# A change to a kernel

A Trainium2 kernel in raw Bass. Each change is traced through the code before it is run; then its result is given, and at the end why.

## The inputs

The reference program's inputs, by name, type and shape:

~~~text
x: float32 [2, 1024, 2048]
ctx_4096: float32 [2, 2048, 2048]
g_xattn: float32 [1]
g_ffn: float32 [1]
L0_xattn_x1_scale: float32 [1]
L0_xattn_x1_zp: float32 [1]
L0_xattn_x2_scale: float32 [1]
L0_xattn_x2_zp: float32 [1]
L0_ffn_A: float32 [4, 16, 2048]
L0_ffn_B: float32 [4, 2048, 16]
L0_ffn_Wr: float32 [4, 2048]
~~~

## The kernel

This version passes the check below. Parts that the changes do not touch are left out, as marked.

~~~python
from contextlib import ExitStack
import concourse.bass as bass
import concourse.mybir as mybir
ALU = mybir.AluOpType
ACT = mybir.ActivationFunctionType
AX = mybir.AxisListType
F32 = mybir.dt.float32
F32R = mybir.dt.float32r
BF16 = mybir.dt.bfloat16
F16 = mybir.dt.float16
I32 = mybir.dt.int32
P = 128
BANK = 512
HALF = 1024
ROUND = 1.5 * 2.0 ** 23
QMAX = 255.0
EPS = 1e-5
LORA_SCALE = 4.0
STAGES = 4
def build(nc, x, ctx_in, g_xattn, g_ffn, s1, z1, s2, z2, lora_a, lora_b, router, out):
    B, M, D = x.shape
    K, N = ctx_in.shape[1:]
    E, R, _ = lora_a.shape
    ER = E * R
    J = ER + E
    KT, NB = K // P, N // BANK
    TILES = B * M // P
    PER_B = M // P
    HALVES = 2 * KT
    Q = HALVES // PER_B
    HK = HALF // P
# ... lines 32 to 35 left out
    with ExitStack() as stack:
        def sb(name, shape, dt):
            return stack.enter_context(nc.sbuf_tensor(name, shape, dt))
        def sem(name):
            return stack.enter_context(nc.semaphore(name))
        q2 = sb("q2", [P, B, KT, N], F16)
        ctx_stage = sb("ctx_stage", [P, STAGES, HALF], F32)
        xt = sb("xt", [P, 2, D], F32)
        x1 = sb("x1", [P, 2, D], F32)
        q1T = sb("q1T", [P, 2, KT, P], F16)
        lora_bT = sb("lora_bT", [P, N], F32R)
        a_parts = sb("a_parts", [P, KT, 3, J], BF16)
# ... lines 48 to 54 left out
        ident_f = sb("ident_f", [P, P], F32)
# ... lines 56 to 69 left out
        par = small(6)
# ... lines 71 to 79 left out
        gain = small(2)
# ... lines 81 to 92 left out
        before = small(E, E)
# ... lines 94 to 106 left out
        def bank(name):
            return stack.enter_context(nc.psum_tensor(name, [P, BANK], F32))
        ps_main = [bank("ps_main0"), bank("ps_main1")]
        ps_turn = [bank("ps_turn0"), bank("ps_turn1")]
        ps_mid = bank("ps_mid")
        ps_gate = bank("ps_gate")
        ps_delta = [bank("ps_delta0"), bank("ps_delta1")]
        par_loaded, a_loaded, b_loaded = sem("par_loaded"), sem("a_loaded"), sem("b_loaded")
        x_loaded = [sem("x_loaded0"), sem("x_loaded1")]
        ctx_loaded = [sem(f"ctx_loaded{q}") for q in range(STAGES)]
        out_stored = [sem(f"out_stored{n}") for n in range(NB)]
        ident_zero, ident_ready, masks_ready = sem("ident_zero"), sem("ident_ready"), sem("masks_ready")
        par_step, consts_ready, tanh_done = sem("par_step"), sem("consts_ready"), sem("tanh_done")
        a_turned, a_split, a_step = sem("a_turned"), sem("a_split"), sem("a_step")
        b_spread, b_turned, b_split, b_step = sem("b_spread"), sem("b_turned"), sem("b_split"), sem("b_step")
        ctx_scaled, ctx_rounded = sem("ctx_scaled"), sem("ctx_rounded")
        ctx_even, ctx_odd = sem("ctx_even"), sem("ctx_odd")
        ctx2_coded = sem("ctx2_coded")
# ... lines 125 to 127 left out
        q1_turned, q1T_ready = sem("q1_turned"), sem("q1T_ready")
        main_done, x1_ready = sem("main_done"), sem("x1_ready")
# ... lines 130 to 140 left out
        def upto(b, i, per, extra):
            return per * b + extra + (i * (2 * per) if not isinstance(i, int) else 0)
        def wait(eng, s, b, i, per, extra):
            if isinstance(i, int) and per * b + extra <= 0:
                return
            eng.wait_ge(s, upto(b, i, per, extra))
        def wait_half(eng, s, b, i, n, unit=16):
            eng.wait_ge(s, unit * (b // 2 + n) + (i * unit if not isinstance(i, int) else 0))
        def slots(eng, body):
            for b in range(3):
                body(b, 0)
            with eng.Fori(0, (PER_B - 4) // 2) as i:
                body(3, i)
                body(4, i)
            body(PER_B - 1, 0)
            with eng.Fori(0, (PER_B - 2) // 2) as i:
                body(PER_B, i)
                body(PER_B + 1, i)
            body(TILES - 2, 0)
            body(TILES - 1, 0)
        def batch(b):
            return 0 if b < PER_B else 1
        def cols(n):
            return slice(n * BANK, (n + 1) * BANK)
        def half(h):
            return slice(h * HALF, (h + 1) * HALF)
        def as16(ps, dt):
            return ps[:, :].bitcast(dt)
        a_raw = x1[:, 0, :]
        b_raw = x1[:, 1, 0:HALF].rearrange("p (e c r) -> p e c r", e=E, r=R)
        b_twice = x1[:, 1, HALF:D].rearrange("p (c d e r) -> p c d e r", d=2, e=E, r=R)
        b_flat = x1[:, 1, HALF:D].rearrange("p (c j) -> p c j", j=P)
        b_cols = lora_bT[:, :].rearrange("q (p c) -> q c p", c=KT)
        NC8 = HALF // P
        @block.sync
        def _(sp):
            for n, v in enumerate((s1, s2, z1, z2, g_xattn, g_ffn)):
                sp.dma_start(par[:, n:n + 1], v.unsqueeze(0).to_broadcast([P, 1])).then_inc(par_loaded, 16)
            def load_x(b, i):
                if b >= 2:
                    wait(sp, x1_ready, b, i, NB, -NB)
                rows = bass.ts(b, P) if isinstance(i, int) else bass.ts(i * 2 + b, P)
                sp.dma_start(xt[:, b % 2, :], x_rows[rows, :]).then_inc(x_loaded[b % 2], 16)
            def load_ctx(row, h, q):
                sp.dma_start(ctx_stage[:, q, :], ctx_rows[row, half(h)]).then_inc(ctx_loaded[q], 16)
            load_x(0, 0)
            for j in range(HALVES):
                if j >= STAGES:
                    sp.wait_ge(ctx_even if j % 2 == 0 else ctx_odd, (j - STAGES) // 2 + 1)
                load_ctx(bass.ts(j // 2, P), j % 2, j % STAGES)
                if j == 3:
                    sp.dma_start(a_raw[0:ER, :], lora_a.rearrange("e r f -> (e r) f")).then_inc(a_loaded, 16)
                    sp.dma_start(a_raw[ER:J, :], router).then_inc(a_loaded, 16)
                    sp.dma_start(x1[:, 1, 0:HALF].rearrange("p (e c) -> p e c", e=E),
                                 lora_b.rearrange("e (p c) r -> p e (c r)", c=KT)).then_inc(b_loaded, 16)
            def slot(b, i):
                if b < TILES - 1:
                    load_x(b + 1, i)
                if b < PER_B:
                    for q in range(Q):
                        if b == 0:
                            sp.wait_ge(ctx_even if q % 2 == 0 else ctx_odd, (HALVES - Q) // 2 + q // 2 + 1)
                        wait(sp, ctx2_coded, b, i, Q, q + 1 - Q)
                        row = (HALVES + Q * b + q) // 2
                        rows = bass.ts(row, P) if isinstance(i, int) else bass.ts(i * Q + row, P)
                        load_ctx(rows, q % 2, q)
                if b >= 2:
                    store_out(b - 2, i, (2, 3))
                if b >= 1:
                    store_out(b - 1, i, (0, 1))
            def store_out(b, i, banks):
                rows = bass.ts(b, P) if isinstance(i, int) else bass.ts(i * 2 + b, P)
                for n in banks:
                    wait(sp, out_ready, b, i, NB, n + 1)
                    sp.dma_start(out_rows[rows, cols(n)], x1[:, b % 2, cols(n)]).then_inc(out_stored[n], 16)
            slots(sp, slot)
            store_out(TILES - 2, 0, (2, 3))
            store_out(TILES - 1, 0, range(NB))
            for n in range(NB):
                sp.wait_ge(out_stored[n], 16 * TILES)
        @block.gpsimd
        def _(pool):
            nc.gpsimd.memset(ident_h[:, :], 0.0).then_inc(ident_zero, 1)
            nc.gpsimd.memset(ident_f[:, :], 0.0).then_inc(ident_zero, 1)
            nc.gpsimd.memset(before[:, :, :], 1.0).then_inc(ident_zero, 1)
            nc.gpsimd.memset(half_neg[:, :], -0.5).then_inc(masks_ready, 1)
            pool.wait_ge(ident_zero, 3)
            for m in (ident_h, ident_f):
                nc.gpsimd.affine_select(out=m[:, :], in_=m[:, :], compare_op=ALU.not_equal, fill=1.0, base=0,
                                        pattern=[[-1, P]], channel_multiplier=1).then_inc(ident_ready, 1)
            nc.gpsimd.affine_select(out=before[:, :, :], in_=before[:, :, :], compare_op=ALU.is_gt, fill=0.0, base=0,
                                    pattern=[[1, E], [-1, E]], channel_multiplier=0).then_inc(masks_ready, 1)
            pool.wait_ge(masks_ready, 2)
            pool.wait_ge(consts_ready, 1)
            def power_x(b, i):
                wait(pool, x_var_ready, b, i, 1, 1)
                nc.gpsimd.tensor_tensor(x_rstd[:, :], x_var[:, :], half_neg[:, :], ALU.pow).then_inc(x_rstd_ready, 1)
            def power_h(b, i):
                wait(pool, h_var_ready, b, i, 1, 1)
                nc.gpsimd.tensor_tensor(h_rstd[:, :], h_var[:, :], half_neg[:, :], ALU.pow).then_inc(h_rstd_ready, 1)
            def code_x(b, i, h):
                wait(pool, x_rounded, b, i, 2, h + 1)
                wait(pool, q1_turned, b, i, 2, h)
                pool.sem_inc(pool_waited, 1)
                nc.gpsimd.tensor_scalar(q1[:, :], w1[:, :], neg_centre[:, 0:1], 1.0, ALU.add, ALU.mult).then_inc(x_coded, 1)
            def low_part(b, i, h):
                wait(pool, h2_ready, b, i, 2, h + 1)
                wait(pool, h_hi_ready, b, i, 2, h + 1)
                wait(pool, lo_turned, b, i, 2, h - 1)
                nc.gpsimd.tensor_tensor(h_lo[:, h, :], h2[:, :], h_hi[:, h, :], ALU.subtract).then_inc(h_lo_ready, 1)
            for j in range(1, HALVES, 2):
                pool.wait_ge(ctx_rounded, j + 1)
                nc.gpsimd.tensor_scalar(q2[:, 0, j // 2, half(1)], ctx_stage[:, j % STAGES, :], neg_centre[:, 1:2], 1.0,
                                        ALU.add, ALU.mult).then_inc(ctx_odd, 1)
                if j == 9:
                    power_x(0, 0)
                if j == 11:
                    code_x(0, 0, 0)
                if j == 13:
                    code_x(0, 0, 1)
            def slot(b, i):
                if b >= 1:
                    power_h(b - 1, i)
                if b < TILES - 1:
                    power_x(b + 1, i)
                if b >= 1:
                    low_part(b - 1, i, 0)
                    low_part(b - 1, i, 1)
                for h in range(2):
                    if b < TILES - 1:
                        code_x(b + 1, i, h)
            slots(pool, slot)
            power_h(TILES - 1, 0)
            for h in range(2):
                low_part(TILES - 1, 0, h)
        @block.scalar
        def _(act):
            act.wait_ge(par_loaded, 96)
            nc.scalar.activation(gates_raw[:, :], par[:, 4:6], ACT.Tanh).then_inc(tanh_done, 1)
            act.wait_ge(consts_ready, 1)
            def scale_ctx(b, i, q, n):
                wait(act, ctx_loaded[q], b, i, 16, 16 * n)
                nc.scalar.activation(ctx_stage[:, q, :], ctx_stage[:, q, :], ACT.Relu,
                                     bias=par[:, 3:4], scale=inv_s[:, 1:2]).then_inc(ctx_scaled, 1)
            def scale_x(b, i, h):
                wait(act, q_scale_ready, b, i, 1, 1)
                wait(act, x_coded, b, i, 2, h)
                nc.scalar.activation(w1[:, :], xt[:, b % 2, half(h)], ACT.Relu,
                                     bias=q_scale[:, 1:2], scale=q_scale[:, 0:1]).then_inc(x_scaled, 1)
            def copy_q1T(b, i, h):
                wait(act, q1_turned, b, i, 2, h + 1)
                nc.scalar.copy(q1T[:, b % 2, h * HK:(h + 1) * HK, :],
                               as16(ps_turn[h], F16).rearrange("p (k m) -> p k m", m=P)).then_inc(q1T_ready, 1)
            def high_part(b, i, h):
                wait(act, h_bias_ready, b, i, 1, 1)
                wait(act, hi_turned, b, i, 2, h - 1)
                nc.scalar.activation(h_hi[:, h, :], x1[:, b % 2, half(h)], ACT.Identity,
                                     bias=h_bias[:, :], scale=h_rstd[:, :]).then_inc(h_hi_ready, 1)
            def normal_half(b, i, h):
                wait(act, h_lo_ready, b, i, 2, h)
                nc.scalar.activation(h2[:, :], x1[:, b % 2, half(h)], ACT.Identity,
                                     bias=h_bias[:, :], scale=h_rstd[:, :]).then_inc(h2_ready, 1)
            def copy_hiT(b, i, h):
                wait(act, hi_turned, b, i, 2, h + 1)
                wait(act, lo_used, b, i, 2, h - 1)
                nc.scalar.copy(hT[:, h, :, :],
                               as16(ps_turn[h], F16).rearrange("p (k m) -> p k m", m=P)).then_inc(hiT_ready, 1)
            def gate_exp(b, i):
                wait(act, shifted_ready, b, i, 1, 1)
                nc.scalar.activation(expd[:, :], shifted[:, :], ACT.Exp).then_inc(exp_done, 1)
            for j in range(HALVES):
                scale_ctx(0, 0, j % STAGES, j // STAGES + 1)
                if j == 12:
                    scale_x(0, 0, 0)
                if j == 15:
                    scale_x(0, 0, 1)
                if j in (20, 21):
                    copy_q1T(0, 0, j - 20)
            def slot(b, i):
                def ctx_half(q):
                    if b < PER_B:
                        scale_ctx(b, i, q, HALVES // STAGES + 1)
                ctx_half(0)
                if b >= 1:
                    high_part(b - 1, i, 0)
                    normal_half(b - 1, i, 0)
                    high_part(b - 1, i, 1)
                ctx_half(1)
                if b >= 1:
                    normal_half(b - 1, i, 1)
                    copy_hiT(b - 1, i, 0)
                    copy_hiT(b - 1, i, 1)
                for h in range(2):
                    if b < TILES - 1:
                        scale_x(b + 1, i, h)
                    ctx_half(2 + h)
                if b < TILES - 1:
                    copy_q1T(b + 1, i, 0)
                    copy_q1T(b + 1, i, 1)
                if b >= 1:
                    gate_exp(b - 1, i)
            slots(act, slot)
            t = TILES - 1
            high_part(t, 0, 0)
            normal_half(t, 0, 0)
# ... lines 346 to 350 left out
        @block.tensor
        def _(pe):
            flag = pe.alloc_register("rest_flag_reg")
            pe.wait_ge(ident_ready, 2)
            pe.wait_ge(a_loaded, 32)
            for g in range(KT // 4):
                if g >= 2:
                    pe.wait_ge(a_split, g - 1)
                for k in range(4 * g, 4 * g + 4):
                    c = (k % 4) * J
                    mm = pe.transpose(ps_main[g % 2][:, c:c + J], a_raw[0:J, k * P:(k + 1) * P], ident_f[0:J, 0:J])
                mm.then_inc(a_turned, 1)
            pe.wait_ge(consts_ready, 1)
            pe.reg_load(flag, rest_any[0:1, 0:1])
            def turn_q1(b, i, h):
                wait(pe, x_coded, b, i, 2, h + 1)
                wait(pe, loT_ready, b, i, 2, h - 3)
                for k in range(HK):
                    mm = pe.transpose(as16(ps_turn[h], F16)[:, k * P:(k + 1) * P], q1[:, k * P:(k + 1) * P], ident_h[:, :])
                mm.then_inc(q1_turned, 1)
            def rests(b, n, acc):
                r1 = [rest_part[:, c, 0:1].to_broadcast([P, P]) for c in range(3)]
                r2 = [rest_part[:, c, 1:2].to_broadcast([P, BANK]) for c in range(3)]
                for k in range(KT):
                    for c in range(3):
                        pe.matmul(acc[:, :], r1[c], q2[:, batch(b), k, cols(n)], start=False, stop=False)
                        pe.matmul(acc[:, :], q1T[:, b % 2, k, :], r2[c], start=False, stop=False)
                        for c2 in range(3):
                            pe.matmul(acc[:, :], r1[c], r2[c2], start=False, stop=False)
            def main(b, i, n):
                acc = ps_main[n % 2]
                wait(pe, q1T_ready, b, i, 2, 2)
                wait(pe, x1_ready, b, i, NB, n - 1)
                if b == 0:
                    pe.wait_ge(a_split, KT // 4)
                for k in range(KT):
                    if b == 0 and n == 0:
                        pe.wait_ge(ctx_even, k + 1)
                        pe.wait_ge(ctx_odd, k + 1)
                    if b == PER_B and n == 0 and k == 0:
                        pe.wait_ge(ctx2_coded, HALVES)
                    if k == KT - 1:
                        with pe.If_ne(flag, 0):
                            rests(b, n, acc)
                    mm = pe.matmul(acc[:, :], q1T[:, b % 2, k, :], q2[:, batch(b), k, cols(n)],
                                   start=(k == 0), stop=(k == KT - 1))
                mm.then_inc(main_done, 1)
            def turn_h(b, i, h, src, ready, turned, free, per, extra):
                wait(pe, ready, b, i, 2, h + 1)
                wait(pe, free, b, i, per, extra)
                for k in range(HK):
                    mm = pe.transpose(as16(ps_turn[h], F16)[:, k * P:(k + 1) * P], src[:, h, k * P:(k + 1) * P], ident_h[:, :])
                mm.then_inc(turned, 1)
            def turn_hi(b, i, h):
                if b == TILES - 1:
# ... lines 406 to 408 left out
            def turn_lo(b, i, h):
                turn_h(b, i, h, h_lo, h_lo_ready, lo_turned, hiT_ready, 2, 1 + h)
            def mid_hi(b, i, h):
                wait(pe, hiT_ready, b, i, 2, h + 1)
                if h == 0:
                    wait(pe, mids_read, b, i, 1, 0)
                for k in range(HK):
                    kk = h * HK + k
                    mm = pe.matmul(ps_mid[:, 0:3 * J], hT[:, h, k, :], a_parts[:, kk, :, :].rearrange("p c j -> p (c j)"),
                                   start=(kk == 0), stop=False)
                mm.then_inc(hi_used, 1)
            def mid_lo(b, i, h):
                wait(pe, loT_ready, b, i, 2, h + 1)
                for k in range(HK):
                    kk = h * HK + k
                    mm = pe.matmul(ps_mid[:, J:3 * J], hT[:, h, k, :], a_parts[:, kk, 0:2, :].rearrange("p c j -> p (c j)"),
                                   start=False, stop=(kk == KT - 1))
                mm.then_inc(lo_used, 1)
                if h == 1:
                    mm_last = mm
                return mm
            def turn_gate(b, i):
                wait(pe, gated_ready, b, i, 1, 1)
                wait(pe, gT_ready, b, i, 1, 0)
                pe.transpose(ps_gate[:, 0:P], gated[:, :, :, :].rearrange("p d e r -> p (d e r)"),
                             ident_f[:, :]).then_inc(gate_turned, 1)
            def delta(b, i, n):
                acc = ps_delta[n % 2]
                wait(pe, gT_ready, b, i, 1, 1)
                wait(pe, out_ready, b, i, NB, n - 1)
                if b == 0:
                    pe.wait_ge(b_split, KT // 4)
                pe.matmul(acc[:, :], gT_hi[:, :], lora_bT[:, cols(n)], start=True, stop=False)
                pe.matmul(acc[:, :], gT_lo[:, :], lora_bT[:, cols(n)], start=False, stop=True).then_inc(delta_done, 1)
            turn_q1(0, 0, 0)
            turn_q1(0, 0, 1)
            for g in range(KT // 4):
                pe.wait_ge(b_spread, g // 2 + 1)
                if g >= 2:
                    pe.wait_ge(b_split, g - 1)
                for c in range(4 * g, 4 * g + 4):
                    mm = pe.transpose(ps_delta[g % 2][:, (c % 4) * P:(c % 4 + 1) * P], b_flat[:, c % NC8, :], ident_f[:, :])
                mm.then_inc(b_turned, 1)
            def slot(b, i):
                main(b, i, 0)
                if b >= 2:
                    delta(b - 2, i, 2)
                    delta(b - 2, i, 3)
                main(b, i, 1)
                if b >= 1:
                    turn_hi(b - 1, i, 0)
                    turn_hi(b - 1, i, 1)
                main(b, i, 2)
                if b >= 1:
                    mid_hi(b - 1, i, 0)
                    mid_hi(b - 1, i, 1)
                    turn_lo(b - 1, i, 0)
                    turn_lo(b - 1, i, 1)
                if b < TILES - 1:
                    turn_q1(b + 1, i, 0)
                    turn_q1(b + 1, i, 1)
                if b >= 1:
                    mid_lo(b - 1, i, 0)
                    mid_lo(b - 1, i, 1)
                main(b, i, 3)
                if b >= 1:
                    turn_gate(b - 1, i)
                    delta(b - 1, i, 0)
                    delta(b - 1, i, 1)
            slots(pe, slot)
# ... lines 479 to 492 left out
        GATE_STEPS = 9
        @block.vector
        def _(dve):
# ... lines 496 to 506 left out
            dve.wait_ge(par_step, 7)
            nc.vector.tensor_tensor(rest_tmp[:, :], rest[:, :], rest_part[:, 0, :], ALU.subtract).then_inc(par_step, 1)
            nc.vector.tensor_reduce(rest_any[:, :], rest_flag[:, :], AX.X, ALU.max).then_inc(par_step, 1)
            dve.wait_ge(par_step, 9)
            nc.vector.tensor_copy(rest_part[:, 1, :], rest_tmp[:, :]).then_inc(par_step, 1)
            dve.wait_ge(par_step, 10)
            nc.vector.tensor_tensor(rest_part[:, 2, :], rest_tmp[:, :], rest_part[:, 1, :], ALU.subtract).then_inc(par_step, 1)
            dve.wait_ge(par_step, 11)
            dve.wait_ge(tanh_done, 1)
            nc.vector.tensor_scalar(gain[:, 0:1], gates_raw[:, 0:1], par[:, 0:1], par[:, 1:2], ALU.mult, ALU.mult).then_inc(par_step, 1)
            nc.vector.tensor_scalar(gain[:, 1:2], gates_raw[:, 1:2], LORA_SCALE, None, ALU.mult).then_inc(par_step, 1)
            dve.wait_ge(par_step, 13)
            nc.vector.memset(x_stats[:, :, :], 0.0).then_inc(consts_ready, 1)
            def split_a(g):
                src = ps_main[g % 2][:, 0:4 * J].rearrange("p (k j) -> p k j", j=J)
                tmp = h2[:, 0:4 * J].rearrange("p (k j) -> p k j", j=J)
                ks = slice(4 * g, 4 * g + 4)
                dve.wait_ge(a_turned, g + 1)
                nc.vector.tensor_copy(a_parts[:, ks, 0, :], src).then_inc(a_step, 1)
                dve.wait_ge(a_step, 3 * g + 1)
                nc.vector.tensor_tensor(tmp, src, a_parts[:, ks, 0, :], ALU.subtract).then_inc(a_step, 1)
                dve.wait_ge(a_step, 3 * g + 2)
                nc.vector.tensor_copy(a_parts[:, ks, 1, :], tmp).then_inc(a_step, 1)
                dve.wait_ge(a_step, 3 * g + 3)
                nc.vector.tensor_tensor(a_parts[:, ks, 2, :], tmp, a_parts[:, ks, 1, :], ALU.subtract).then_inc(a_split, 1)
            def spread_b(r):
                if r == 0:
                    dve.wait_ge(b_loaded, 16)
                else:
                    dve.wait_ge(b_turned, 2)
                for d in range(2):
                    for e in range(E):
                        mv = nc.vector.tensor_copy(b_twice[:, :, d, e, :], b_raw[:, e, r * NC8:(r + 1) * NC8, :])
                mv.then_inc(b_spread, 1)
            def split_b(g):
                src = ps_delta[g % 2][:, :].rearrange("q (c p) -> q c p", p=P)
                tmp = h2[:, 0:BANK].rearrange("q (c p) -> q c p", p=P)
                cs = slice(4 * g, 4 * g + 4)
                dve.wait_ge(b_turned, g + 1)
                if g:
                    dve.wait_ge(b_split, g)
                nc.vector.tensor_copy(b_cols[0:ER, cs, :], src[0:ER]).then_inc(b_step, 1)
                nc.vector.tensor_copy(tmp[ER:P].bitcast(F32R), src[ER:P]).then_inc(b_step, 1)
                dve.wait_ge(b_step, 2 * g + 2)
                nc.vector.tensor_tensor(b_cols[ER:P, cs, :], src[ER:P], tmp[ER:P], ALU.subtract).then_inc(b_split, 1)
            def round_ctx(b, i, q, extra):
                wait(dve, ctx_scaled, b, i, Q, extra)
                nc.vector.tensor_scalar(ctx_stage[:, q, :], ctx_stage[:, q, :], QMAX, ROUND, ALU.min, ALU.add).then_inc(ctx_rounded, 1)
            def code_ctx(batch_of, k, q, coded):
                nc.vector.tensor_scalar(q2[:, batch_of, k, half(q % 2)], ctx_stage[:, q, :], neg_centre[:, 1:2], None,
                                        ALU.add).then_inc(coded, 1)
            def stats_x(b, i):
                wait_half(dve, x_loaded[b % 2], b, i, 1)
                for n in range(NB):
                    nc.vector.bn_stats(x_stats[:, n, :], xt[:, b % 2, cols(n)]).then_inc(x_stat_step, 1)
                wait(dve, x_stat_step, b, i, NB + 1, NB)
                dve.sem_inc(dve_waited, 1)
                nc.vector.bn_aggr(x_mv[:, :], x_stats[:, :, :].rearrange("p n s -> p (n s)")).then_inc(x_stat_step, 1)
                wait(dve, x_stat_step, b, i, NB + 1, NB + 1)
                nc.vector.tensor_scalar(x_var[:, :], x_mv[:, 1:2], EPS, None, ALU.add).then_inc(x_var_ready, 1)
            def scale_of_x(b, i):
                wait(dve, x_rstd_ready, b, i, 1, 1)
                wait(dve, x_scaled, b, i, 2, 0)
                nc.vector.tensor_scalar(q_scale[:, 0:1], x_rstd[:, :], inv_s[:, 0:1], None, ALU.mult).then_inc(q_step, 1)
                nc.vector.tensor_scalar(q_neg[:, :], x_rstd[:, :], inv_s[:, 0:1], -1.0, ALU.mult, ALU.mult).then_inc(q_step, 1)
                wait(dve, q_step, b, i, 2, 2)
                nc.vector.tensor_scalar(q_scale[:, 1:2], x_mv[:, 0:1], q_neg[:, :], par[:, 2:3], ALU.mult, ALU.add).then_inc(q_scale_ready, 1)
            def round_x(b, i, h):
                wait(dve, x_scaled, b, i, 2, h + 1)
                nc.vector.tensor_scalar(w1[:, :], w1[:, :], QMAX, ROUND, ALU.min, ALU.add).then_inc(x_rounded, 1)
            def add_main(b, i, n):
                wait(dve, main_done, b, i, NB, n + 1)
                wait(dve, out_stored[n], b, i, 16, -16)
                nc.vector.scalar_tensor_tensor(out=x1[:, b % 2, cols(n)], in0=ps_main[n % 2][:, :], scalar=gain[:, 0:1],
                                               in1=xt[:, b % 2, cols(n)], op0=ALU.mult, op1=ALU.add).then_inc(x1_ready, 1)
            def stats_h(b, i, n):
                wait(dve, x1_ready, b, i, NB, n + 1)
                nc.vector.bn_stats(h_stats[:, n, :], x1[:, b % 2, cols(n)]).then_inc(h_stat_step, 1)
            def var_h(b, i):
                wait(dve, h_stat_step, b, i, NB + 1, NB)
                dve.sem_inc(dve_waited, 1)
                nc.vector.bn_aggr(h_mv[:, :], h_stats[:, :, :].rearrange("p n s -> p (n s)")).then_inc(h_stat_step, 1)
                wait(dve, h_stat_step, b, i, NB + 1, NB + 1)
                nc.vector.tensor_scalar(h_var[:, :], h_mv[:, 1:2], EPS, None, ALU.add).then_inc(h_var_ready, 1)
            def bias_h(b, i):
                wait(dve, h_rstd_ready, b, i, 1, 1)
                nc.vector.tensor_scalar(h_bias[:, :], h_mv[:, 0:1], h_rstd[:, :], -1.0, ALU.mult, ALU.mult).then_inc(h_bias_ready, 1)
            def copy_loT(b, i, h):
                wait(dve, lo_turned, b, i, 2, h + 1)
                wait(dve, hi_used, b, i, 2, h + 1)
                nc.vector.tensor_copy(hT[:, h, :, :],
                                      as16(ps_turn[h], F16).rearrange("p (k m) -> p k m", m=P)).then_inc(loT_ready, 1)
            def gating(b, i):
                def step(n):
                    wait(dve, gate_step, b, i, GATE_STEPS, n)
# ... lines 602 to 628 left out
                nc.vector.tensor_tensor(gated[:, :, :, :],
                                        mids[:, 0:ER].rearrange("p (e r) -> p e r", r=R).unsqueeze(1).to_broadcast([P, 2, E, R]),
                                        gate[:, :].unsqueeze(1).unsqueeze(3).to_broadcast([P, 2, E, R]), ALU.mult).then_inc(gated_ready, 1)
            def split_gate(b, i):
                wait(dve, gate_turned, b, i, 1, 1)
                wait(dve, delta_done, b, i, NB, 0)
                nc.vector.tensor_copy(gT_hi[:, :], ps_gate[:, 0:P]).then_inc(gT_step, 1)
                wait(dve, gT_step, b, i, 1, 1)
                nc.vector.tensor_tensor(gT_lo[:, :], ps_gate[:, 0:P], gT_hi[:, :].bitcast(F32), ALU.subtract).then_inc(gT_ready, 1)
            def add_delta(b, i, n):
                wait(dve, delta_done, b, i, NB, n + 1)
                nc.vector.tensor_tensor(x1[:, b % 2, cols(n)], ps_delta[n % 2][:, :], x1[:, b % 2, cols(n)],
                                        ALU.add).then_inc(out_ready, 1)
            for j in range(HALVES):
                round_ctx(0, 0, j % STAGES, j + 1)
                if j % 2 == 0:
                    dve.wait_ge(ctx_rounded, j + 1)
                    code_ctx(0, j // 2, j % STAGES, ctx_even)
                if j == 5:
                    stats_x(0, 0)
                if j == 9:
                    scale_of_x(0, 0)
                if j == 12:
                    round_x(0, 0, 0)
                if j == 15:
                    round_x(0, 0, 1)
                if j in (16, 18, 20, 22):
                    split_a((j - 16) // 2)
                if j == 23:
                    spread_b(0)
                if j in (24, 25):
                    split_b(j - 24)
                if j == 26:
                    spread_b(1)
                if j in (28, 29):
                    split_b(j - 26)
            def slot(b, i):
                def ctx_half(q):
                    if b < PER_B:
                        k = (Q * b + q) // 2
                        round_ctx(b, i, q, HALVES + q + 1)
                        wait(dve, ctx_rounded, b, i, Q, HALVES + q + 1)
                        code_ctx(1, k if isinstance(i, int) else i * Q + k, q, ctx2_coded)
                if b >= 1:
                    bias_h(b - 1, i)
                ctx_half(0)
                if b < TILES - 1:
                    stats_x(b + 1, i)
                ctx_half(1)
                add_main(b, i, 0)
                if b >= 2:
                    add_delta(b - 2, i, 2)
                    add_delta(b - 2, i, 3)
                stats_h(b, i, 0)
                if b < TILES - 1:
                    scale_of_x(b + 1, i)
                add_main(b, i, 1)
                stats_h(b, i, 1)
                for h in range(2):
                    if b < TILES - 1:
                        round_x(b + 1, i, h)
                    ctx_half(2 + h)
                add_main(b, i, 2)
                stats_h(b, i, 2)
                if b >= 1:
                    copy_loT(b - 1, i, 0)
                    copy_loT(b - 1, i, 1)
                    gating(b - 1, i)
                add_main(b, i, 3)
                if b >= 1:
                    split_gate(b - 1, i)
                stats_h(b, i, 3)
                var_h(b, i)
                if b >= 1:
                    add_delta(b - 1, i, 0)
                    add_delta(b - 1, i, 1)
            slots(dve, slot)
# ... lines 706 to 715 left out
_INS = ["x", "ctx_4096", "g_xattn", "g_ffn", "L0_xattn_x1_scale", "L0_xattn_x1_zp", "L0_xattn_x2_scale",
        "L0_xattn_x2_zp", "L0_ffn_A", "L0_ffn_B", "L0_ffn_Wr"]
def kernel(**inputs):
# ... lines 719 to 723 left out
    for name in _INS:
        a = np.ascontiguousarray(inputs[name])
        arrays[f"in_{name}"] = a
        args.append(nc.dram_tensor(f"in_{name}", a.shape, mybir.dt.from_np(a.dtype), kind="ExternalInput").ap())
    shape = inputs["x"].shape
    out = nc.dram_tensor("out_x", shape, F32, kind="ExternalOutput").ap()
# ... lines 730 to 733 left out
~~~

## The check

Each version is built for the chip and then run in the instruction-level simulator with its race detector on. The run must end, and the outputs must be finite and agree with the reference within bounds. A version can fail by a data race, a semaphore race, a deadlock, NaN or inf, wrong values, a read of memory that it has not written, or a refusal by the build. The simulator fills memory that was never written with NaN and refuses most reads of bytes that still belong to an earlier tile.

## Change 1, to the kernel above

~~~diff
--- before.py
+++ after.py
@@ -111,14 +111,16 @@
         ps_mid = bank("ps_mid")
         ps_gate = bank("ps_gate")
         ps_delta = [bank("ps_delta0"), bank("ps_delta1")]
+        ps_first = ps_main + ps_delta
+        ps_small = [ps_mid, ps_gate]
         par_loaded, a_loaded, b_loaded = sem("par_loaded"), sem("a_loaded"), sem("b_loaded")
         x_loaded = [sem("x_loaded0"), sem("x_loaded1")]
         ctx_loaded = [sem(f"ctx_loaded{q}") for q in range(STAGES)]
         out_stored = [sem(f"out_stored{n}") for n in range(NB)]
         ident_zero, ident_ready, masks_ready = sem("ident_zero"), sem("ident_ready"), sem("masks_ready")
         par_step, consts_ready, tanh_done = sem("par_step"), sem("consts_ready"), sem("tanh_done")
-        a_turned, a_split, a_step = sem("a_turned"), sem("a_split"), sem("a_step")
-        b_spread, b_turned, b_split, b_step = sem("b_spread"), sem("b_turned"), sem("b_split"), sem("b_step")
+        weights_turned, weights_split = sem("weights_turned"), sem("weights_split")
+        a_step, b_spread, b_step = sem("a_step"), sem("b_spread"), sem("b_step")
         ctx_scaled, ctx_rounded = sem("ctx_scaled"), sem("ctx_rounded")
         ctx_even, ctx_odd = sem("ctx_even"), sem("ctx_odd")
         ctx2_coded = sem("ctx2_coded")
@@ -174,8 +176,6 @@
         NC8 = HALF // P
         @block.sync
         def _(sp):
-            for n, v in enumerate((s1, s2, z1, z2, g_xattn, g_ffn)):
-                sp.dma_start(par[:, n:n + 1], v.unsqueeze(0).to_broadcast([P, 1])).then_inc(par_loaded, 16)
             def load_x(b, i):
                 if b >= 2:
                     wait(sp, x1_ready, b, i, NB, -NB)
@@ -184,7 +184,9 @@
             def load_ctx(row, h, q):
                 sp.dma_start(ctx_stage[:, q, :], ctx_rows[row, half(h)]).then_inc(ctx_loaded[q], 16)
             load_x(0, 0)
-            for j in range(HALVES):
+            for n, v in enumerate((s1, s2, z1, z2, g_xattn, g_ffn)):
+                sp.dma_start(par[:, n:n + 1], v.unsqueeze(0).to_broadcast([P, 1])).then_inc(par_loaded, 16)
+            for j in range(HALVES + Q):
                 if j >= STAGES:
                     sp.wait_ge(ctx_even if j % 2 == 0 else ctx_odd, (j - STAGES) // 2 + 1)
                 load_ctx(bass.ts(j // 2, P), j % 2, j % STAGES)
@@ -193,19 +195,19 @@
                     sp.dma_start(a_raw[ER:J, :], router).then_inc(a_loaded, 16)
                     sp.dma_start(x1[:, 1, 0:HALF].rearrange("p (e c) -> p e c", e=E),
                                  lora_b.rearrange("e (p c) r -> p e (c r)", c=KT)).then_inc(b_loaded, 16)
+                if j == 7:
+                    load_x(1, 0)
             def slot(b, i):
-                if b < TILES - 1:
+                if 1 <= b < TILES - 1:
                     load_x(b + 1, i)
-                if b < PER_B:
+                if b >= 2:
+                    store_out(b - 2, i, (2, 3))
+                if b < PER_B - 1:
                     for q in range(Q):
-                        if b == 0:
-                            sp.wait_ge(ctx_even if q % 2 == 0 else ctx_odd, (HALVES - Q) // 2 + q // 2 + 1)
-                        wait(sp, ctx2_coded, b, i, Q, q + 1 - Q)
-                        row = (HALVES + Q * b + q) // 2
+                        wait(sp, ctx2_coded, b, i, Q, q + 1)
+                        row = (HALVES + Q * (b + 1) + q) // 2
                         rows = bass.ts(row, P) if isinstance(i, int) else bass.ts(i * Q + row, P)
                         load_ctx(rows, q % 2, q)
-                if b >= 2:
-                    store_out(b - 2, i, (2, 3))
                 if b >= 1:
                     store_out(b - 1, i, (0, 1))
             def store_out(b, i, banks):
@@ -248,27 +250,26 @@
                 wait(pool, h_hi_ready, b, i, 2, h + 1)
                 wait(pool, lo_turned, b, i, 2, h - 1)
                 nc.gpsimd.tensor_tensor(h_lo[:, h, :], h2[:, :], h_hi[:, h, :], ALU.subtract).then_inc(h_lo_ready, 1)
+            power_x(0, 0)
             for j in range(1, HALVES, 2):
                 pool.wait_ge(ctx_rounded, j + 1)
                 nc.gpsimd.tensor_scalar(q2[:, 0, j // 2, half(1)], ctx_stage[:, j % STAGES, :], neg_centre[:, 1:2], 1.0,
                                         ALU.add, ALU.mult).then_inc(ctx_odd, 1)
-                if j == 9:
-                    power_x(0, 0)
-                if j == 11:
-                    code_x(0, 0, 0)
+                if j in (1, 5):
+                    code_x(0, 0, j // 4)
                 if j == 13:
-                    code_x(0, 0, 1)
+                    power_x(1, 0)
+                if j in (17, 21):
+                    code_x(1, 0, (j - 17) // 4)
             def slot(b, i):
                 if b >= 1:
                     power_h(b - 1, i)
-                if b < TILES - 1:
-                    power_x(b + 1, i)
-                if b >= 1:
                     low_part(b - 1, i, 0)
                     low_part(b - 1, i, 1)
-                for h in range(2):
-                    if b < TILES - 1:
-                        code_x(b + 1, i, h)
+                if 1 <= b < TILES - 1:
+                    power_x(b + 1, i)
+                    code_x(b + 1, i, 0)
+                    code_x(b + 1, i, 1)
             slots(pool, slot)
             power_h(TILES - 1, 0)
             for h in range(2):
@@ -310,35 +311,39 @@
                 nc.scalar.activation(expd[:, :], shifted[:, :], ACT.Exp).then_inc(exp_done, 1)
             for j in range(HALVES):
                 scale_ctx(0, 0, j % STAGES, j // STAGES + 1)
-                if j == 12:
-                    scale_x(0, 0, 0)
-                if j == 15:
-                    scale_x(0, 0, 1)
-                if j in (20, 21):
-                    copy_q1T(0, 0, j - 20)
+                if j in (0, 3):
+                    scale_x(0, 0, j // 3)
+                if j in (8, 9):
+                    copy_q1T(0, 0, j - 8)
+                if j in (16, 19):
+                    scale_x(1, 0, (j - 16) // 3)
+                if j in (26, 27):
+                    copy_q1T(1, 0, j - 26)
             def slot(b, i):
                 def ctx_half(q):
                     if b < PER_B:
                         scale_ctx(b, i, q, HALVES // STAGES + 1)
-                ctx_half(0)
                 if b >= 1:
                     high_part(b - 1, i, 0)
                     normal_half(b - 1, i, 0)
                     high_part(b - 1, i, 1)
+                ctx_half(0)
                 ctx_half(1)
                 if b >= 1:
                     normal_half(b - 1, i, 1)
                     copy_hiT(b - 1, i, 0)
                     copy_hiT(b - 1, i, 1)
+                ahead = 1 <= b < TILES - 1
                 for h in range(2):
-                    if b < TILES - 1:
+                    if ahead:
                         scale_x(b + 1, i, h)
                     ctx_half(2 + h)
-                if b < TILES - 1:
+                if ahead:
                     copy_q1T(b + 1, i, 0)
+                if b >= 1:
+                    gate_exp(b - 1, i)
+                if ahead:
                     copy_q1T(b + 1, i, 1)
-                if b >= 1:
-                    gate_exp(b - 1, i)
             slots(act, slot)
             t = TILES - 1
             high_part(t, 0, 0)
@@ -351,15 +356,6 @@
         @block.tensor
         def _(pe):
             flag = pe.alloc_register("rest_flag_reg")
-            pe.wait_ge(ident_ready, 2)
-            pe.wait_ge(a_loaded, 32)
-            for g in range(KT // 4):
-                if g >= 2:
-                    pe.wait_ge(a_split, g - 1)
-                for k in range(4 * g, 4 * g + 4):
-                    c = (k % 4) * J
-                    mm = pe.transpose(ps_main[g % 2][:, c:c + J], a_raw[0:J, k * P:(k + 1) * P], ident_f[0:J, 0:J])
-                mm.then_inc(a_turned, 1)
             pe.wait_ge(consts_ready, 1)
             pe.reg_load(flag, rest_any[0:1, 0:1])
             def turn_q1(b, i, h):
@@ -379,21 +375,22 @@
                             pe.matmul(acc[:, :], r1[c], r2[c2], start=False, stop=False)
             def main(b, i, n):
                 acc = ps_main[n % 2]
-                wait(pe, q1T_ready, b, i, 2, 2)
-                wait(pe, x1_ready, b, i, NB, n - 1)
-                if b == 0:
-                    pe.wait_ge(a_split, KT // 4)
+                if b == 1 and n < 2:
+                    pe.wait_ge(x1_ready, n + 1)
+                else:
+                    wait(pe, x1_ready, b, i, NB, n - 1)
+                if b == PER_B and n == 0:
+                    pe.wait_ge(ctx2_coded, HALVES)
                 for k in range(KT):
-                    if b == 0 and n == 0:
-                        pe.wait_ge(ctx_even, k + 1)
-                        pe.wait_ge(ctx_odd, k + 1)
-                    if b == PER_B and n == 0 and k == 0:
-                        pe.wait_ge(ctx2_coded, HALVES)
+                    if n == 0 and k % HK == 0:
+                        wait(pe, q1T_ready, b, i, 2, k // HK + 1)
                     if k == KT - 1:
                         with pe.If_ne(flag, 0):
                             rests(b, n, acc)
                     mm = pe.matmul(acc[:, :], q1T[:, b % 2, k, :], q2[:, batch(b), k, cols(n)],
                                    start=(k == 0), stop=(k == KT - 1))
+                    if n == 3 and k == KT - 3:
+                        turn_gate(b - 1, i)
                 mm.then_inc(main_done, 1)
             def turn_h(b, i, h, src, ready, turned, free, per, extra):
                 wait(pe, ready, b, i, 2, h + 1)
@@ -414,6 +411,8 @@
                     wait(pe, mids_read, b, i, 1, 0)
                 for k in range(HK):
                     kk = h * HK + k
+                    if b == 0 and kk == 0:
+                        pe.wait_ge(weights_split, 8)
                     mm = pe.matmul(ps_mid[:, 0:3 * J], hT[:, h, k, :], a_parts[:, kk, :, :].rearrange("p c j -> p (c j)"),
                                    start=(kk == 0), stop=False)
                 mm.then_inc(hi_used, 1)
@@ -436,20 +435,44 @@
                 acc = ps_delta[n % 2]
                 wait(pe, gT_ready, b, i, 1, 1)
                 wait(pe, out_ready, b, i, NB, n - 1)
-                if b == 0:
-                    pe.wait_ge(b_split, KT // 4)
                 pe.matmul(acc[:, :], gT_hi[:, :], lora_bT[:, cols(n)], start=True, stop=False)
                 pe.matmul(acc[:, :], gT_lo[:, :], lora_bT[:, cols(n)], start=False, stop=True).then_inc(delta_done, 1)
             turn_q1(0, 0, 0)
             turn_q1(0, 0, 1)
-            for g in range(KT // 4):
-                pe.wait_ge(b_spread, g // 2 + 1)
-                if g >= 2:
-                    pe.wait_ge(b_split, g - 1)
-                for c in range(4 * g, 4 * g + 4):
-                    mm = pe.transpose(ps_delta[g % 2][:, (c % 4) * P:(c % 4 + 1) * P], b_flat[:, c % NC8, :], ident_f[:, :])
-                mm.then_inc(b_turned, 1)
+            def turn_weights(u):
+                dst = ps_small[u % 2]
+                if u >= 2:
+                    pe.wait_ge(weights_split, u - 1)
+                if u == 0:
+                    pe.wait_ge(a_loaded, 32)
+                for c in range(4):
+                    if u < 4:
+                        k = 4 * u + c
+                        mm = pe.transpose(dst[:, c * J:(c + 1) * J], a_raw[0:J, k * P:(k + 1) * P], ident_f[0:J, 0:J])
+                    else:
+                        pe.wait_ge(b_spread, (u - 4) // 2 + 1)
+                        mm = pe.transpose(dst[:, c * P:(c + 1) * P], b_flat[:, (4 * (u - 4) + c) % NC8, :], ident_f[:, :])
+                mm.then_inc(weights_turned, 1)
+            pe.wait_ge(q1T_ready, 2)
+            for k in range(KT):
+                pe.wait_ge(ctx_even, k + 1)
+                pe.wait_ge(ctx_odd, k + 1)
+                if k == KT - 1:
+                    with pe.If_ne(flag, 0):
+                        for n in range(NB):
+                            rests(0, n, ps_first[n])
+                for n in range(NB):
+                    mm = pe.matmul(ps_first[n][:, :], q1T[:, 0, k, :], q2[:, 0, k, cols(n)],
+                                   start=(k == 0), stop=(k == KT - 1))
+                    if k == KT - 1:
+                        mm.then_inc(main_done, 1)
+                if k < 8:
+                    turn_weights(k)
+                if k in (11, 12):
+                    turn_q1(1, 0, k - 11)
             def slot(b, i):
+                if b == 0:
+                    return
                 main(b, i, 0)
                 if b >= 2:
                     delta(b - 2, i, 2)
@@ -466,13 +489,13 @@
                     turn_lo(b - 1, i, 1)
                 if b < TILES - 1:
                     turn_q1(b + 1, i, 0)
-                    turn_q1(b + 1, i, 1)
                 if b >= 1:
                     mid_lo(b - 1, i, 0)
                     mid_lo(b - 1, i, 1)
                 main(b, i, 3)
-                if b >= 1:
-                    turn_gate(b - 1, i)
+                if b < TILES - 1:
+                    turn_q1(b + 1, i, 1)
+                if b >= 1:
                     delta(b - 1, i, 0)
                     delta(b - 1, i, 1)
             slots(pe, slot)
@@ -517,38 +540,38 @@
             nc.vector.tensor_scalar(gain[:, 1:2], gates_raw[:, 1:2], LORA_SCALE, None, ALU.mult).then_inc(par_step, 1)
             dve.wait_ge(par_step, 13)
             nc.vector.memset(x_stats[:, :, :], 0.0).then_inc(consts_ready, 1)
+            dve.wait_ge(consts_ready, 1)
             def split_a(g):
-                src = ps_main[g % 2][:, 0:4 * J].rearrange("p (k j) -> p k j", j=J)
+                src = ps_small[g % 2][:, 0:4 * J].rearrange("p (k j) -> p k j", j=J)
                 tmp = h2[:, 0:4 * J].rearrange("p (k j) -> p k j", j=J)
                 ks = slice(4 * g, 4 * g + 4)
-                dve.wait_ge(a_turned, g + 1)
+                dve.wait_ge(weights_turned, g + 1)
                 nc.vector.tensor_copy(a_parts[:, ks, 0, :], src).then_inc(a_step, 1)
                 dve.wait_ge(a_step, 3 * g + 1)
                 nc.vector.tensor_tensor(tmp, src, a_parts[:, ks, 0, :], ALU.subtract).then_inc(a_step, 1)
                 dve.wait_ge(a_step, 3 * g + 2)
                 nc.vector.tensor_copy(a_parts[:, ks, 1, :], tmp).then_inc(a_step, 1)
                 dve.wait_ge(a_step, 3 * g + 3)
-                nc.vector.tensor_tensor(a_parts[:, ks, 2, :], tmp, a_parts[:, ks, 1, :], ALU.subtract).then_inc(a_split, 1)
+                nc.vector.tensor_tensor(a_parts[:, ks, 2, :], tmp, a_parts[:, ks, 1, :], ALU.subtract).then_inc(weights_split, 1)
             def spread_b(r):
                 if r == 0:
                     dve.wait_ge(b_loaded, 16)
                 else:
-                    dve.wait_ge(b_turned, 2)
+                    dve.wait_ge(weights_turned, 6)
                 for d in range(2):
                     for e in range(E):
                         mv = nc.vector.tensor_copy(b_twice[:, :, d, e, :], b_raw[:, e, r * NC8:(r + 1) * NC8, :])
                 mv.then_inc(b_spread, 1)
             def split_b(g):
-                src = ps_delta[g % 2][:, :].rearrange("q (c p) -> q c p", p=P)
+                src = ps_small[g % 2][:, :].rearrange("q (c p) -> q c p", p=P)
                 tmp = h2[:, 0:BANK].rearrange("q (c p) -> q c p", p=P)
                 cs = slice(4 * g, 4 * g + 4)
-                dve.wait_ge(b_turned, g + 1)
-                if g:
-                    dve.wait_ge(b_split, g)
+                dve.wait_ge(weights_turned, g + 5)
+                dve.wait_ge(weights_split, g + 4)
                 nc.vector.tensor_copy(b_cols[0:ER, cs, :], src[0:ER]).then_inc(b_step, 1)
                 nc.vector.tensor_copy(tmp[ER:P].bitcast(F32R), src[ER:P]).then_inc(b_step, 1)
                 dve.wait_ge(b_step, 2 * g + 2)
-                nc.vector.tensor_tensor(b_cols[ER:P, cs, :], src[ER:P], tmp[ER:P], ALU.subtract).then_inc(b_split, 1)
+                nc.vector.tensor_tensor(b_cols[ER:P, cs, :], src[ER:P], tmp[ER:P], ALU.subtract).then_inc(weights_split, 1)
             def round_ctx(b, i, q, extra):
                 wait(dve, ctx_scaled, b, i, Q, extra)
                 nc.vector.tensor_scalar(ctx_stage[:, q, :], ctx_stage[:, q, :], QMAX, ROUND, ALU.min, ALU.add).then_inc(ctx_rounded, 1)
@@ -577,7 +600,7 @@
             def add_main(b, i, n):
                 wait(dve, main_done, b, i, NB, n + 1)
                 wait(dve, out_stored[n], b, i, 16, -16)
-                nc.vector.scalar_tensor_tensor(out=x1[:, b % 2, cols(n)], in0=ps_main[n % 2][:, :], scalar=gain[:, 0:1],
+                nc.vector.scalar_tensor_tensor(out=x1[:, b % 2, cols(n)], in0=(ps_main[n % 2] if b else ps_first[n])[:, :], scalar=gain[:, 0:1],
                                                in1=xt[:, b % 2, cols(n)], op0=ALU.mult, op1=ALU.add).then_inc(x1_ready, 1)
             def stats_h(b, i, n):
                 wait(dve, x1_ready, b, i, NB, n + 1)
@@ -639,29 +662,30 @@
                 wait(dve, delta_done, b, i, NB, n + 1)
                 nc.vector.tensor_tensor(x1[:, b % 2, cols(n)], ps_delta[n % 2][:, :], x1[:, b % 2, cols(n)],
                                         ALU.add).then_inc(out_ready, 1)
+            stats_x(0, 0)
+            scale_of_x(0, 0)
             for j in range(HALVES):
                 round_ctx(0, 0, j % STAGES, j + 1)
                 if j % 2 == 0:
                     dve.wait_ge(ctx_rounded, j + 1)
                     code_ctx(0, j // 2, j % STAGES, ctx_even)
-                if j == 5:
-                    stats_x(0, 0)
+                if j in (1, 4):
+                    round_x(0, 0, j // 4)
+                if j in (4, 6, 8, 10):
+                    split_a((j - 4) // 2)
                 if j == 9:
-                    scale_of_x(0, 0)
-                if j == 12:
-                    round_x(0, 0, 0)
+                    spread_b(0)
+                if j in (12, 14):
+                    split_b((j - 12) // 2)
+                if j == 11:
+                    stats_x(1, 0)
                 if j == 15:
-                    round_x(0, 0, 1)
-                if j in (16, 18, 20, 22):
-                    split_a((j - 16) // 2)
-                if j == 23:
-                    spread_b(0)
-                if j in (24, 25):
-                    split_b(j - 24)
-                if j == 26:
                     spread_b(1)
-                if j in (28, 29):
-                    split_b(j - 26)
+                    scale_of_x(1, 0)
+                if j in (17, 20):
+                    round_x(1, 0, (j - 17) // 3)
+                if j in (18, 22):
+                    split_b((j - 10) // 4)
             def slot(b, i):
                 def ctx_half(q):
                     if b < PER_B:
@@ -669,36 +693,43 @@
                         round_ctx(b, i, q, HALVES + q + 1)
                         wait(dve, ctx_rounded, b, i, Q, HALVES + q + 1)
                         code_ctx(1, k if isinstance(i, int) else i * Q + k, q, ctx2_coded)
+                ahead = 1 <= b < TILES - 1
                 if b >= 1:
                     bias_h(b - 1, i)
                 ctx_half(0)
-                if b < TILES - 1:
-                    stats_x(b + 1, i)
-                ctx_half(1)
+                if b == 0:
+                    ctx_half(1)
                 add_main(b, i, 0)
+                stats_h(b, i, 0)
                 if b >= 2:
                     add_delta(b - 2, i, 2)
                     add_delta(b - 2, i, 3)
-                stats_h(b, i, 0)
-                if b < TILES - 1:
-                    scale_of_x(b + 1, i)
+                if ahead:
+                    stats_x(b + 1, i)
                 add_main(b, i, 1)
                 stats_h(b, i, 1)
-                for h in range(2):
-                    if b < TILES - 1:
-                        round_x(b + 1, i, h)
-                    ctx_half(2 + h)
+                if ahead:
+                    scale_of_x(b + 1, i)
+                if b >= 1:
+                    ctx_half(1)
+                if ahead:
+                    round_x(b + 1, i, 0)
                 add_main(b, i, 2)
                 stats_h(b, i, 2)
+                if ahead:
+                    round_x(b + 1, i, 1)
                 if b >= 1:
                     copy_loT(b - 1, i, 0)
                     copy_loT(b - 1, i, 1)
+                    ctx_half(2)
                     gating(b - 1, i)
+                    split_gate(b - 1, i)
                 add_main(b, i, 3)
-                if b >= 1:
-                    split_gate(b - 1, i)
                 stats_h(b, i, 3)
                 var_h(b, i)
+                if b == 0:
+                    ctx_half(2)
+                ctx_half(3)
                 if b >= 1:
                     add_delta(b - 1, i, 0)
                     add_delta(b - 1, i, 1)
~~~

### Trace

1. The diff, hunk by hunk.
- Names: `ps_first` = ps_main + ps_delta, `ps_small` = [ps_mid, ps_gate]. The pairs a_turned/b_turned and a_split/b_split merge into `weights_turned` and `weights_split`.
- Sync: the par loads move behind load_x(0). The prologue loads HALVES + Q ctx halves, with load_x(1) at j == 7. Slot b loads the ctx halves of slot b+1 and stores banks 2, 3 first.
- Pool: power_x(0) comes before the loop. code_x(0) is at j = 1, 5; power_x(1) at 13; code_x(1) at 17, 21. The slot body is reordered.
- Scalar: scale_x(0) at j = 0, 3; copy_q1T(0) at 8, 9; scale_x(1) at 16, 19; copy_q1T(1) at 26, 27. The slot is reordered.
- Tensor: the early A transposes and the `ident_ready` wait go. `main` takes its q1T waits by k and calls turn_gate at k == KT-3 of n == 3. mid_hi waits `weights_split` 8. Tile 0 becomes a k-outer loop over four banks, with turn_weights(k) for k < 8 and turn_q1(1) at 11, 12.
- Vector: a consts_ready wait is added, and the splits read ps_small. stats_x(0) and scale_of_x(0) precede the loop; split_a is at j = 4, 6, 8, 10; the spread, split_b and tile 1 work move; the slot is reordered.

2. Sizes. code_ctx uses ctx_stage slot q for q < Q and STAGES = 4. With Q = 4 and KT = 16 (A is turned in KT // 4 groups, and the eight turn_weights cover A and B), HALVES = 32, PER_B = 8 and TILES = 16. Of these sizes, steps 5 to 10 below use only STAGES = 4.

3. Sync prologue loads. Load j ≥ 4 waits for ctx_even or ctx_odd at (j-4)//2+1: load 4 even 1, load 5 odd 1, load 8 even 3, load 9 odd 3, load 35 odd 16. Pool makes 16 odd increments, so the last target exists. In slot 0, load q waits ctx2_coded q+1 and takes row (36+q)//2. In the Fori, i adds Q = 4 rows, which is two tiles of two rows. Slot b's scale waits ctx_loaded[q] at 16·b + 144, the ninth load for b = 0, and that is one of loads 32..35. The counts agree.

4. Does PE read the identities before they are written, now that `pe.wait_ge(ident_ready, 2)` is gone? turn_q1(0,0,0) waits x_coded 1. Pool issues that code_x after `pool.wait_ge(masks_ready, 2)`, whose second increment comes from the select on `before`, issued after both identity selects. Each Q7 core takes its share of the instructions in order, and completion needs all eight cores (the Trainium skill's GPSIMD reference), so both identities are complete by then.

5. Start of tile 0. DVE runs stats_x(0), then scale_of_x(0), which waits x_rstd_ready 1. Pool's power_x(0,0) sits before its loop and needs only x_var_ready 1 from DVE. scale_of_x then gives q_scale_ready 1, so ACT at j = 0 can run scale_x(0,0,0). Nothing blocks here.

6. The first trips of each engine, by number.
- DVE j = 0: round (ctx_rounded 1), code (ctx_even 1).
- DVE j = 1: round (ctx_rounded 2), then round_x(0,0,0) gives x_rounded 1.
- Pool j = 1: ctx_rounded 2 is met, giving ctx_odd 1; code_x(0,0,0) gives x_coded 1.
- PE: turn_q1(0,0,0) gives q1_turned 1.
- DVE j = 2, 3: ctx_rounded 4, ctx_even 2.
- Pool j = 3: ctx_odd 2. ACT j = 3: scale_x(0,0,1) waits x_coded 1, met, and gives x_scaled 2.
- DVE j = 4: round gives ctx_rounded 5, code gives ctx_even 3, round_x(0,0,1) gives x_rounded 2, and then `if j in (4, 6, 8, 10): split_a((j - 4) // 2)` calls split_a(0).

7. What meets split_a(0)'s `dve.wait_ge(weights_turned, g + 1)`, value 1? The only incrementer is turn_weights, first called as turn_weights(0) after the k = 0 matmuls. Those follow `pe.wait_ge(q1T_ready, 2)`. No transpose of A comes before that point any more.

8. Who brings q1T_ready to 2? ACT's copy_q1T(0,0,1), at j == 9, which waits q1_turned 2. PE's turn_q1(0,0,1) waits x_coded 2. Pool increments x_coded a second time in code_x(0,0,1), at `if j in (1, 5)` with j = 5. At the top of that trip stands `pool.wait_ge(ctx_rounded, j + 1)`, value 6.

9. Can ctx_rounded be 6? It is incremented only by round_ctx. Trips j = 0..4 give 5. The sixth is round_ctx at DVE j = 5, placed after split_a(0) in program order. The Trainium skill's page on PSUM says the VectorE queue is strict FIFO, so it cannot pass the waiting split. The circle closes: DVE split_a(0) → PE q1T_ready 2 → x_coded 2 → Pool j = 5 → ctx_rounded 6 → DVE j = 5.

10. Could another path free it? A second path closes as well: ACT reaches copy_q1T(0,0,1) only after scale_ctx for j = 9. That needs load 9, which waits ctx_odd 3, made by Pool at j = 5 behind the same ctx_rounded 6. No timing changes these counts, so neither cycle depends on the schedule.

11. Remaining places, briefly. ps_delta0/1 hold tile 0's n = 2, 3 until add_main(0,2) and (0,3). delta(0,0) waits gT_ready 1, made in DVE slot 1 after both. a_raw is overwritten by add_main(0), which waits main_done, issued after PE's transposes. turn_weights(u) for u ≥ 2 waits weights_split u-1, so the bank's earlier split has finished.

12. turn_gate inside main(b,3) writes ps_gate, while the open group is in ps_main1, another bank, so its has_written bits stay. It needs gated_ready for b-1. gating is partly left out, but its call stands before add_main(b,3) on DVE, and mid_lo precedes main(b,3) on PE.

13. Weighing. The mid-tile changes show no conflict in the printed lines. Step 9 gives a circular wait, certain on every schedule, in the first trips of the prologue and before any output is stored. The expected result is a stop with DVE waiting for weights_turned 1, PE for x_coded 2 and Pool for ctx_rounded 6. The forecast is a deadlock.

Verdict before the run: it deadlocks (chance of passing: 3 in 100).

### Result

The version deadlocked.

~~~text
DeadlockException: Deadlock detected!
simulate(): machine quiescent with 43 timeline(s) still parked — deadlock:
  core 0 I-13188: parked on SemWait { wait: SyncWait { sync_type: semaphore, id: 119, ant_name: Some("weights_turned"), wait_mode: sem_ge_imm, wait_value: Some(1), wait_reg: None }, receive_overhead_ns: 7 }
  core 0 I-1325: parked on SemWait { wait: SyncWait { sync_type: semaphore, id: 136, ant_name: Some("x_coded"), wait_mode: sem_ge_imm, wait_value: Some(2), wait_reg: None }, receive_overhead_ns: 29 }
[cut]
~~~

## Trying a fix

Step 9 found it: I-13188 is `split_a(0)` at weights_turned 1, I-1325 the PE at x_coded 2. The splits must follow j = 5. The same slip recurs: Pool's j = 21 `code_x` awaits q1_turned 3, but PE's k = 11 awaits ctx_odd 12, Pool's j = 23.

~~~diff
--- before.py
+++ after.py
@@ -469,6 +469,6 @@
                 if k < 8:
                     turn_weights(k)
-                if k in (11, 12):
-                    turn_q1(1, 0, k - 11)
+                if k in (10, 11):
+                    turn_q1(1, 0, k - 10)
             def slot(b, i):
                 if b == 0:
@@ -672,6 +672,6 @@
                 if j in (1, 4):
                     round_x(0, 0, j // 4)
-                if j in (4, 6, 8, 10):
-                    split_a((j - 4) // 2)
+                if j in (6, 8, 10, 12):
+                    split_a((j - 6) // 2)
                 if j == 9:
                     spread_b(0)
~~~

DVE now gives ctx_rounded 6 before its first split, so x_coded 2 and q1T_ready 2 can follow. `split_a(3)` still precedes `split_b(0)` in trip 12. PE's k = 10 needs ctx_odd 11, which Pool gives in trip 21 before `code_x`, so q1_turned 3 arrives. Later counts close on paper. The risk is a race or a wait in the reordered slots or left-out lines. Chance of passing: 86 in 100.

The patched version passed the check.

The run confirms that the two hunks together pass; neither was tested alone, so the second circle rests on the code, and the patched version was not run on a chip. "The splits must follow j = 5" holds only while `turn_weights(0)` stays behind PE's wait for x_coded 2 in `turn_q1(0, 0, 1)`. On the code, another mend of the first circle is to call it between `turn_q1(0, 0, 0)` and `turn_q1(0, 0, 1)`; ahead of `pe.wait_ge(q1T_ready, 2)` alone would not be enough. That was not run. The patch cures both circles: each split of A moves two DVE trips later, and each `turn_q1` of tile 1 one k earlier.

## Why change 1 failed

The rule, from the code and the skill's strict FIFO for VectorE, is that a queue cannot pass its own unmet wait, so whatever supplies the wait must not need a later instruction of that queue. Before the change, A's transposes stood on PE ahead of every wait for `q1T_ready`, and the splits came only from j = 16.

The second circle, which no run showed alone, follows the same rule between Pool and PE. It was absent before, because `code_x(1, 0, 1)` stood in slot 0, after the last `ctx_odd` of Pool's prologue.

A chip would hang too (not run).

The trace in hindsight. The forecast of the trace was right, with the reported cause. Step 9 decided it: "Trips j = 0..4 give 5" against the value 6 that Pool awaits. The wait for `ctx_rounded` 6 is not in the printed part of the message.

Step 13 is false in "The mid-tile changes show no conflict in the printed lines". The trace never followed tile 1's prologue, so it missed the circle between `code_x(1, 0, 1)` and PE's k = 11; the patched version does not have it.

Step 12 leans partly on `gating`, which is partly left out. The deadlock settles nothing in steps 11 and 12.

To carry over. When prologue work is moved to an earlier loop trip, list for each moved wait the trip of every other engine that must supply it, and check that this trip needs no increment made later in the waiting queue; go on to the other moved calls after the first circle.
